# A change to a kernel

A Trainium2 kernel in raw Bass. Each change is traced through the code before it is run; then its result is given, and at the end why.

## The inputs

From the reference program:

~~~python
kernel_name = 'mk_adaln_attn_ffn_d2_seqx_r8_2a09cc'
~~~

The reference program's inputs, by name, type and shape:

~~~text
x: float32 [32, 32, 256]
itok_B_1_198: int32 [32]
itok_B_0_7: int32 [32]
cond_1: float32 [32, 1]
itok_Bx257_0_4111: int32 [32, 257]
itok_B_37_3939: int32 [32]
L0_cond_weights: float32 [200, 32, 32]
L0_attn_ln_g: float32 [256]
L0_attn_ln_b: float32 [256]
L0_attn_Wq: float32 [256, 256]
L0_attn_bq: float32 [256]
L0_attn_Wk: float32 [256, 256]
L0_attn_bk: float32 [256]
L0_attn_Wv: float32 [256, 256]
L0_attn_bv: float32 [256]
L0_attn_Wo: float32 [256, 256]
L0_attn_bo: float32 [256]
L0_cond2_Wg: float32 [256, 1024]
L0_cond2_Wu: float32 [256, 1024]
L0_cond2_Wd: float32 [1024, 256]
L0_cond2_Ag: float32 [8, 256, 16]
L0_cond2_Bg: float32 [8, 16, 1024]
L0_cond2_Au: float32 [8, 256, 16]
L0_cond2_Bu: float32 [8, 16, 1024]
L0_cond2_Ad: float32 [8, 1024, 16]
L0_cond2_Bd: float32 [8, 16, 256]
L0_ffn_w_gate: float32 [1024, 256]
L0_ffn_w_up: float32 [1024, 256]
L0_ffn_w_down: float32 [256, 1024]
L1_cond_Wq: float32 [256, 256]
L1_cond_Wk: float32 [256, 256]
L1_cond_Wv: float32 [256, 256]
L1_cond_Wo: float32 [256, 256]
L1_attn_Wq: float32 [256, 256]
L1_attn_Wk: float32 [256, 256]
L1_attn_Wv: float32 [256, 256]
L1_attn_Wo: float32 [256, 256]
L1_attn_bank_weights: float32 [16, 4]
L1_attn_memories: float32 [4, 16, 16, 16]
L1_attn_memory_norms: float32 [4, 16, 16]
L1_cond2_Wq: float32 [256, 256]
L1_cond2_Wk: float32 [128, 256]
L1_cond2_Wv: float32 [128, 256]
L1_cond2_Wo: float32 [256, 256]
L1_cond2_q_norm_scale: float32 [32]
L1_cond2_k_norm_scale: float32 [32]
L1_cond2_k_blocks: float32 [4112, 4, 16, 32]
L1_cond2_v_blocks: float32 [4112, 4, 16, 32]
L1_ffn_Wr: float32 [16, 256]
L1_ffn_bias: float32 [16]
L1_ffn_Wg: float32 [16, 256, 128]
L1_ffn_Wu: float32 [16, 256, 128]
L1_ffn_Wd: float32 [16, 128, 256]
L1_ffn_sWg: float32 [256, 128]
L1_ffn_sWu: float32 [256, 128]
L1_ffn_sWd: float32 [128, 256]
~~~

## The kernel

This version passes the check below. Parts that the changes do not touch are left out, as marked.

~~~python
import itertools
from contextlib import ExitStack
import numpy as np
import concourse.bass as bass
from concourse import mybir
F32 = mybir.dt.float32
F32R = mybir.dt.float32r
I32 = mybir.dt.int32
U32 = mybir.dt.uint32
ALU = mybir.AluOpType
ACT = mybir.ActivationFunctionType
AXX = mybir.AxisListType.X
P = 128
B, S, D = 32, 32, 256
T = B * S
KC = D // P
NT = T // P
HALF = T // 2
NH, HD = 16, 16
HID = 1024
NAD, RANK = 8, 16
NBANK = 4
NE = 16
GRP, PHD = 4, 32
BLK, WIN, NSLOT = 16, 128, 257
NKEY = WIN + S
NU = (NKEY + BLK - 1) // BLK + 1
# ... lines 28 to 30 left out
NOVER = 15
N_TILE = 16 + NOVER
MOE_W = 3 * D
LOW = 3
ROW = D + 2
# ... lines 36 to 80 left out
def rows(v):
    return np.broadcast_to(v.reshape(1, -1), (P, v.size))
def layout(i):
# ... lines 84 to 93 left out
    for a in range(2):
        pick = np.arange(P) // HD % 2 == a
# ... lines 96 to 149 left out
    f["wP"] = np.concatenate([chunks(proj), np.concatenate([wo_k, np.zeros((P, KC, NE), wo_k.dtype)], axis=2).reshape(P, -1)],
                             axis=1)
# ... lines 152 to 160 left out
def program(nc, small_at, x_tok_d, x_feat_d, mix_table, small_d, ints_d, wA_d, wB_d, wF_d, wG_d, wL_d, wP_d,
            cache, wR_d, wE_d, out):
    new_kv = nc.dram_tensor("new_kv", [T, 2 * P], F32).ap()
    sorted_d = nc.dram_tensor("sorted", [N_TILE * P, ROW], F32).ap()
    chosen_d = nc.dram_tensor("chosen", [2 * T, D], F32).ap()
    MOE_COLS = (NE + 1) * MOE_W
    with ExitStack() as ctx:
        sems = {}
        def sem(name):
            if name not in sems:
                sems[name] = ctx.enter_context(nc.semaphore(name))
            return sems[name]
# ... lines 173 to 176 left out
        xT = sb("xT", KC * T)[:, :].rearrange("p (c t) -> p c t", c=KC)
        wbig = sb("wbig", wF_d.shape[1] + wG_d.shape[1])
        wbig_at = nc.sbuf_base - 4 * wbig.shape[1]
# ... lines 180 to 183 left out
        work = sb("work", 22016)
# ... lines 185 to 187 left out
        ps = ctx.enter_context(nc.psum_tensor("ps", [P, 8, 512], F32))
        def const(name):
            a, b = small_at[name]
            return small[:, a:b]
        def cut(t, at, n):
            return t[:, at:at + n]
# ... lines 194 to 238 left out
        def split_buf(name, base, at, cols):
            return nc.alloc_sbuf_tensor_at(name, [P, cols], F32R, offset=base + 4 * at)[:, :]
        n_int = ints_d.shape[1] - NT - 1 - 2 * NT
        token_id = ints[:, n_int:n_int + 2 * NT]
        no_token = ints[:, n_int + 2 * NT:n_int + 2 * NT + 1]
        blank = cut(wmid, 5504, ROW)
        xs = split_buf("x_split", work_at, 13312, 4096).rearrange("p (s c t) -> p s c t", s=2, c=KC)
        gus = split_buf("gate_up_split", work_at, 17408, 3072).rearrange("p (r s m n) -> p r s m n", r=2, s=2, m=6)
        dns = split_buf("down_split", work_at, 20480, 1536).rearrange("p (r s n) -> p r s n", r=2, s=2)
# ... lines 248 to 254 stand in the diff
        zs = [split_buf(name, work_at, at, 2048).rearrange("p (m t) -> p m t", m=2)
              for name, at in (("z_hi", 6656), ("z_lo", 0))]
# ... lines 257 to 263 left out
        class Attention:
# ... lines 265 to 271 left out
            def s(self, name):
                return sem("att_" + name)
            def wait(self, engine, name, count):
                engine.wait_ge(self.s(name), count + (0 if self.biased else ATT_TOTAL[name]))
            def tensor(self, pe):
                s, inp = self.s, self.inp
# ... lines 278 to 383 left out
            def vector(self, dve):
                s = self.s
                def keep_values(i):
# ... lines 387 to 391 left out
                    for a in range(2):
                        if self.biased:
                            for g in range(2):
                                ins = nc.vector.tensor_tensor(vpar[:, 2 * i + g, a, :, a * HD:(a + 1) * HD],
# ... lines 396 to 458 left out
            def scalar(self, act):
# ... lines 460 to 487 left out
                def place(g):
# ... lines 489 to 562 left out
                        shift(g)
# ... lines 564 to 570 stand in the diff
                self.add, self.out_to = add, out_to
# ... lines 572 to 577 stand in the diff
                if lora:
                    self.units = [(n, p) for n in range(2) for p in range(nj)]
                    self.splits = [j for n in range(2) for j in self.blocks]
                else:
                    self.units = [(n, p) for p in range(nj) for n in range(2)]
                    self.splits = self.blocks
# ... lines 584 to 586 left out
            def s(self, name):
                return sem("ffn_" + name)
# ... lines 589 to 600 left out
            def tensor(self, pe):
                s, inp = self.s, self.inp
# ... lines 603 to 608 left out
                                mm = nc.tensor.matmul(ps[:, (0, 6)[n] + m, :], self.lora["first"][m][:, k, :],
                                                      inp[:, k, n * HALF:(n + 1) * HALF], start=(k == 0), stop=(k == KC - 1))
# ... lines 611 to 668 left out
            def x_split_vector(self, dve, n):
                s = self.s
# ... lines 671 to 683 stand in the diff
                    self.wait(dve, "sum_done", n + 1)
                else:
                    self.wait(dve, "down_done", self.n_units - 1 + n)
                for oc in range(KC):
                    to = self.out_to[:, oc, n * HALF:(n + 1) * HALF]
# ... lines 689 to 744 left out
            def split_down(self, act, k):
# ... lines 746 to 748 left out
                nc.scalar.activation(self.dns[:, k % 2, 0, 0:self.dn_cols], self.down[:, j, :], ACT.Copy).then_inc(s("dn_hi"), 1)
            def schedule(self, i):
# ... lines 751 to 754 left out
                keep = lambda k: k if k is not None and k < self.n_splits else None
# ... lines 756 to 769 stand in the diff
                    for n, m in itertools.product(range(2), range(2)):
                        self.wait(act, "z_ready", 2 * n + m + 1)
                        nc.scalar.activation(zs[0][:, m, n * HALF:(n + 1) * HALF], zmid[2 * n + m], ACT.Copy)\
                            .then_inc(s("z_hi"), 1)
                for i, (n, p) in enumerate(self.units):
                    self.wait(act, "gate_done", i + 1)
                    if i >= 2:
                        self.wait(act, "h_ready", i - 1)
                    nc.scalar.activation(gated[:, i % 2, :], ps[:, 4 + 2 * (i % 2), :], ACT.Silu).then_inc(s("act_ready"), 1)
                    gu, dn = self.schedule(i)
                    if gu is not None:
                        self.split_gate_up(act, gu)
                    self.wait(act, "h_ready", i + 1)
                    if i >= 2:
                        self.wait(act, "down_done", i - 1)
                    nc.scalar.activation(hs[:, i % 2, 0, :], hid[:, i % 3, :], ACT.Copy).then_inc(s("h_hi"), 1)
                    if dn is not None:
                        self.split_down(act, dn)
                    if self.following and i == self.nj + 2:
                        self.following.x_split_scalar(act, 0)
                    if self.extra_scalar:
                        self.extra_scalar(act, i)
# ... lines 792 to 816 left out
        def tmp(n, rows=B):
            tmp_at[0] += n
            return work[0:rows, tmp_at[0] - n:tmp_at[0]]
        tab, first, tw, ulen, base, rr = tmp(NSLOT), tmp(NU), tmp(NU), tmp(1), tmp(1), tmp(1)
# ... lines 821 to 839 left out
        def prep_steps(dve):
            ts, tt, stt = nc.vector.tensor_scalar, nc.vector.tensor_tensor, nc.vector.scalar_tensor_tensor
# ... lines 842 to 912 left out
            bw, own = const("bw_all"), const("bw_own")
# ... lines 914 to 934 left out
        def prep_run(dve):
            steps = prep_steps(dve)
            done = [0]
            def run(n):
                for _ in range(n):
                    _, step = next(steps)
# ... lines 941 to 976 left out
        def lin_tensor(pe):
# ... lines 978 to 995 left out
            def spread(n, x):
# ... lines 997 to 1003 left out
                for i in range(2):
                    for q in range(2):
                        rows, r = slice(64 * q + 32 * c, 64 * q + 32 * c + 32), 2 * (x % 2) + i
# ... lines 1007 to 1067 left out
            dve.wait_ge(sem("sorted_blank"), 16)
# ... lines 1069 to 1148 left out
        newkv = cut(work, 8192, 2048).rearrange("p (g f) -> p g f", g=NT)
# ... lines 1150 to 1165 left out
        masks = split_buf("masks", wbig_at, page_free, B // 4 * NKEY).rearrange("p (q j) -> p q j", q=B // 4)
        token_r = split_buf("token_rows", wbig_at, page_free + B // 4 * NKEY, P)
# ... lines 1168 to 1174 stand in the diff
        LOGIT_BANK = 6
        gsc = small_buf(KC * PHD).rearrange("p (a f) -> p a f", a=2)
# ... lines 1177 to 1222 left out
            tt(o, o, ms.unsqueeze(3).to_broadcast([P, 4, heads, PHD]), ALU.mult).then_inc(sem("page_rot"), 1)
        def page_tensor(pe):
# ... lines 1225 to 1246 left out
                pe.wait_ge(sem("page_rot"), n + 3)
                pe.wait_ge(sem("page_v_raw"), 2)
# ... lines 1249 to 1259 left out
                    pe.wait_ge(sem("page_kT"), 2 * q4)
# ... lines 1261 to 1264 left out
                pe.wait_ge(sem("page_kT"), 2 * (b // 4) + 2)
# ... lines 1266 to 1307 left out
                mm.then_inc(sem("page_pv"), 1)
            def logits(q4):
                pe.wait_ge(sem("page_o"), q4 + 1)
                for k in range(KC):
                    mm = nc.tensor.matmul(ps[:, LOGIT_BANK, D + q4 * NE:D + (q4 + 1) * NE], oT[:, k, q4 * P:(q4 + 1) * P],
                                          page_wo[:, k, D:D + NE], start=(k == 0), stop=(k == KC - 1))
                mm.then_inc(sem("route_logit"), 1)
            pe.wait_ge(sem("fold_kept"), 2)
            keys(0)
            scores(0)
# ... lines 1318 to 1333 stand in the diff
            for name in ("k", "q"):
                for n in range(2):
                    rotate(dve, name, n)
            for n in range(2):
                dve.wait_ge(sem("page_qt"), 2 * n + 1)
                for g in range(GRP):
                    nc.vector.tensor_scalar(qmask[:, 16 * n:16 * n + 16, g, 0, :],
                                            ps[:, n, :].rearrange("p (b t) -> p b t", t=S),
                                            const("quad16")[:, g:g + 1], None, ALU.mult).then_inc(sem("page_qm"), 1)
            def before(b):
# ... lines 1344 to 1346 left out
            def after(b):
                dve.wait_ge(sem("page_exp"), 2 * b + 2)
                nc.vector.reciprocal(pst[:, b, 4:6], pst[:, b, 2:4]).then_inc(sem("page_rec"), 1)
                dve.wait_ge(sem("page_rec"), b + 1)
                r = pst[:, b, 4:6].unsqueeze(2)
                if b % 4 == 0 and b:
                    dve.wait_ge(sem("page_lturned"), b // 4)
                x = pex[:, b % 3]
                tt(plast[:, :, b % 4, :], x[:, :, P:NKEY], r.to_broadcast([P, 2, S]), ALU.mult).then_inc(sem("page_norm"), 1)
                tt(x[:, :, 0:P], x[:, :, 0:P], r.to_broadcast([P, 2, P]), ALU.mult).then_inc(sem("page_norm"), 1)
            def keep(b):
                dve.wait_ge(sem("page_turned"), b + 1)
                if b % 4 == 0 and b:
# ... lines 1360 to 1365 stand in the diff
                if 1 <= b <= B:
# ... lines 1367 to 1372 stand in the diff
                got = ps[:, bank + 2 * n:bank + 2 * n + 2, :].rearrange("p b (g x) -> p (b g) x", g=2)
                i = n + (0 if name == "k" else 2)
                nc.scalar.activation(raw.rearrange("p g k f -> p g (k f)"), got[:, :, 0:heads * PHD],
                                     ACT.Copy).then_inc(sem("page_raw"), 1)
# ... lines 1377 to 1381 left out
                                         ACT.Copy).then_inc(sem("page_v_raw"), 1)
# ... lines 1383 to 1386 left out
            act.wait_ge(sem("sorted_blank"), 16)
# ... lines 1388 to 1401 left out
            act.wait_ge(sem("page_rot"), 4)
# ... lines 1403 to 1411 left out
                    act.wait_ge(sem("page_pv"), q4 - 1)
# ... lines 1413 to 1415 left out
                act.wait_ge(sem("page_pv"), q4 + 1)
# ... lines 1417 to 1423 left out
                    act.wait_ge(sem("page_new"), 32)
# ... lines 1425 to 1427 left out
                    .then_inc(sem("page_kT"), 1)
                nc.scalar.activation(kT[:, :, P:NKEY], ps[:, 1, 0:P].rearrange("p (b j) -> p b j", b=4), ACT.Copy)\
                    .then_inc(sem("page_kT"), 1)
            keep_keys(0)
            for b in range(B):
# ... lines 1433 to 1436 left out
                for a in range(2):
                    nc.scalar.activation(pex[:, b % 3, a, :], ps[:, 2 + b % 2, a * NKEY:(a + 1) * NKEY], ACT.Exp,
                                         bias=pst[:, b, a:a + 1], accum_out=pst[:, b, 2 + a:3 + a])\
# ... lines 1440 to 1457 stand in the diff
        bidxu = int_buf(64).rearrange("p (g x) -> p g x", g=NT)
# ... lines 1459 to 1468 stand in the diff
        x_tile = cut(wbig, 0, N_TILE * ROW).rearrange("p (t f) -> p t f", t=N_TILE)
        homes = [(wmid, 2048 + MOE_W * k) for k in range(5)] + [(wbig, 8000 + MOE_W * k) for k in range(2)]
# ... lines 1471 to 1475 left out
        unit = cut(work, 512, 256).rearrange("p (r f) -> p r f", r=2)
# ... lines 1477 to 1521 stand in the diff
                        mm = nc.tensor.matmul(ps[:, WO_BANK[n][c], :], page_wo[:, k, c * P:(c + 1) * P],
# ... lines 1523 to 1614 stand in the diff
            nc.vector.tensor_copy(over_w, jw).then_inc(sem("route_place"), 1)
# ... lines 1616 to 1688 left out
        def experts_scalar(act):
            for t in range(N_TILE + 1):
# ... lines 1691 to 1695 left out
                if t >= 1:
                    u = t - 1
                    act.wait_ge(sem("tile_down"), u + 1)
                    if u == 0:
                        act.wait_ge(sem("sent"), 16 * 2 * NT)
                    if u >= 8 and u % 4 == 0:
# ... lines 1702 to 1731 stand in the diff
        att_b.beside_vector = lin_first_vector
# ... lines 1733 to 1742 left out
        wguE, wdE = [shared[:, a:a + n * w].rearrange("p (k n) -> p k n", k=n) for a, n, w in ((0, 2 * KC, P), (2 * D, 1, D))]
        lora = {"first": [ag, au], "down_second": bd[:, 0, :]}
        state = {}
# ... lines 1746 to 1757 left out
            nc.tensor.matmul(ps[:, 3, 64:64 + 3 * B * NWR], row("ones"), spread.rearrange("p k b s -> p (k b s)"),
                             start=True, stop=True).then_inc(sem("prep_spread"), 1)
# ... lines 1760 to 1766 left out
        def gather(dst, table, rows, bound=None):
# ... lines 1768 to 1776 left out
        ffn_a = Gated([], xT, wguA, wdA, HID // P, ("att_out", 0), "ld_wF", ("att_pv_done", NT), ("att_pv_done", NT),
                      lora=lora, out_to=yT, extra_tensor=prep_tensor, extra_vector=prep_vector(0))
# ... lines 1779 to 1786 stand in the diff
            sp.dma_start(ints[:, :], ints_d).then_inc(sem("ld_ints"), 16)
            sp.dma_start(x_tok.rearrange("p g f -> p (g f)"), x_tok_d).then_inc(sem("ld_x_tok"), 16)
            sp.dma_start(small[:, 0:n_early], small_d[:, 0:n_early]).then_inc(sem("ld_early"), 16)
            for pair in range(NT // 2):
                sp.wait_ge(sem(f"mix_gather{pair}"), 32)
                if pair == 1:
                    sp.dma_start(wmid[:, 0:2048], wA_d).then_inc(sem("ld_wA"), 16)
            sp.dma_start(small[:, n_early:], small_d[:, n_early:]).then_inc(sem("ld_small"), 16)
# ... lines 1795 to 1798 left out
            for i in range(pieces):
                sp.wait_ge(sem("att_scores_done"), i + 1)
                sp.dma_start(wbig[:, cuts[i]:cuts[i + 1]], wF_d[:, cuts[i]:cuts[i + 1]]).then_inc(sem("ld_wF"), 16)
            sp.wait_ge(sem("att_scores_done"), 4)
            sp.dma_start(wbig[:, n:n + wG_d.shape[1]], wG_d).then_inc(sem("ld_wG"), 16)
            sp.dma_start(wmid[:, 2048:4096], wB_d).then_inc(sem("ld_late"), 16)
            sp.dma_start(wmid[:, 4096:4096 + wL_d.shape[1]], wL_d).then_inc(sem("ld_late"), 16)
            sp.dma_start(wrt[:, :], wR_d).then_inc(sem("ld_late"), 16)
            sp.wait_ge(sem("att_out"), ATT_TOTAL["out"])
            sp.dma_start(sorted_d.rearrange("(t p) f -> p t f", p=P),
# ... lines 1809 to 1824 stand in the diff
                sp.dma_start(x_tile[:, t, :], sorted_d.rearrange("(t p) f -> p t f", p=P)[:, t, :]).then_inc(sem(f"x_read{n}"), 16)
            sp.wait_ge(sem("route_place"), 3)
            sp.wait_ge(sem("ffn_out"), moe.count("out", 4))
            for j in range(NOVER):
                if j >= 3:
                    sp.wait_ge(sem(f"w_over{j % 3}"), 16 * (j // 3))
                row = nc.sync.value_load(over_w[0:1, j:j + 1], min_val=0, max_val=NE * P)
                sp.dma_start(w_over[j], wE_d[bass.ds(row, P), :]).then_inc(sem(f"w_over{j % 3}"), 16)
# ... lines 1833 to 1845 left out
        def _(pool):
# ... lines 1847 to 1860 left out
            pool.wait_ge(sem("page_new"), 32)
# ... lines 1862 to 1866 left out
                    pool.wait_ge(sem("page_pv"), q4 - 1)
# ... lines 1868 to 1870 left out
            pool.wait_ge(sem("page_rot"), 2)
            for n, t in enumerate(order):
# ... lines 1873 to 1875 left out
                gather(kv[:, t, :], new_kv, new_rowi[:, t:t + 1], T - 1).then_inc(sem(f"overlay{q4 % 4}"), 16)
                if n % 5 == 4 and n >= 10:
                    last_values(n // 5 - 2)
# ... lines 1879 to 1884 stand in the diff
            act.wait_ge(sem("masks"), 1)
            z = zeros.unsqueeze(1).to_broadcast([P, 8, 512])
            nc.scalar.activation(vpar.rearrange("p g a h d -> p g (a h d)"), z, ACT.Copy).then_inc(sem("zeroed"), 1)
            nc.scalar.activation(pdiag.rearrange("p r h q -> p (r h q)").rearrange("p (k x) -> p k x", k=8), z, ACT.Copy)\
# ... lines 1889 to 1904 left out
        def _(dve):
# ... lines 1906 to 1960 left out
        def _(pe):
# ... lines 1962 to 2006 left out
~~~

## The check

Each version is built for the chip and then run in the instruction-level simulator with its race detector on. The run must end, and the outputs must be finite and agree with the reference within bounds. A version can fail by a data race, a semaphore race, a deadlock, NaN or inf, wrong values, a read of memory that it has not written, or a refusal by the build. The simulator fills memory that was never written with NaN and refuses most reads of bytes that still belong to an earlier tile.

## Change 1, to the kernel above

~~~diff
--- before.py
+++ after.py
@@ -248,7 +248,7 @@
         hs = split_buf("hidden_split", wmid_at, 0, 2048).rearrange("p (r s t) -> p r s t", r=2, s=2)
         xs_e = split_buf("x_split_shared", wbig_at, 0, 4096).rearrange("p (s c t) -> p s c t", s=2, c=KC)
         gus_e = split_buf("gate_up_split_shared", wbig_at, 4096, 3072).rearrange("p (r s m n) -> p r s m n", r=2, s=2, m=6)
-        dns_e = split_buf("down_split_shared", wbig_at, 8000, 1536).rearrange("p (r s n) -> p r s n", r=2, s=2)
+        dns_e = split_buf("down_split_shared", wbig_at, 12544, 512).rearrange("p (r s n) -> p r s n", r=1, s=2)
         THREE = ((0, 0), (0, 1), (1, 0))
         gated = cut(work, 4096, 1024).rearrange("p (r x) -> p r x", r=2)
         hid = cut(work, 5120, 1536).rearrange("p (r x) -> p r x", r=3)
@@ -564,7 +564,7 @@
         class Gated:
             def __init__(self, earlier, inp, gate_up, down, nj, in_ready, load, gu_free, dn_free, lora=None,
                          add=False, out_to=None, extra_tensor=None, extra_vector=None, extra_scalar=None, extra_gpsimd=None,
-                         splits=None):
+                         splits=None, source=None, split_ahead=False):
                 self.earlier, self.inp, self.gate_up, self.down, self.nj = earlier, inp, gate_up, down, nj
                 self.in_ready, self.load, self.lora = in_ready, load, lora
                 self.gu_free, self.dn_free = gu_free, dn_free
@@ -572,6 +572,8 @@
                 self.extra_tensor, self.extra_vector, self.extra_scalar = extra_tensor, extra_vector, extra_scalar
                 self.extra_gpsimd = extra_gpsimd
                 self.xs, self.gus, self.dns = splits or (xs, gus, dns)
+                self.source = source or (lambda n, c: inp[:, c, n * HALF:(n + 1) * HALF])
+                self.split_ahead = split_ahead
                 self.blocks = list(range(nj))
                 self.following = None
                 self.early = 0
@@ -671,13 +673,13 @@
                 h = slice(n * HALF, (n + 1) * HALF)
                 for c in range(KC):
                     self.wait(dve, "x_hi", 2 * n + c + 1)
-                    nc.vector.tensor_tensor(self.xs[:, 1, c, h], self.inp[:, c, h], self.xs[:, 0, c, h].bitcast(F32),
+                    nc.vector.tensor_tensor(self.xs[:, 1, c, h], self.source(n, c), self.xs[:, 0, c, h].bitcast(F32),
                                             ALU.subtract).then_inc(s("x_lo"), 1)
             def x_split_scalar(self, act, n):
                 h = slice(n * HALF, (n + 1) * HALF)
                 for c in range(KC):
                     act.wait_ge(sem(self.in_ready[0]), self.in_ready[1] + 2 * n + c + 1)
-                    nc.scalar.activation(self.xs[:, 0, c, h], self.inp[:, c, h], ACT.Copy).then_inc(self.s("x_hi"), 1)
+                    nc.scalar.activation(self.xs[:, 0, c, h], self.source(n, c), ACT.Copy).then_inc(self.s("x_hi"), 1)
             def keep_sums(self, dve, n):
                 s = self.s
                 if self.lora:
@@ -756,14 +758,17 @@
                 return keep(gu), keep(dn)
             def first_splits(self):
                 return (0, 1) if self.lora else (0,)
-            def scalar(self, act):
-                s = self.s
+            def first_weights(self, act):
                 act.wait_ge(sem(self.load), 48 if self.lora else 16)
                 act.wait_ge(sem(self.gu_free[0]), self.gu_free[1])
                 for k in self.first_splits():
                     self.split_gate_up(act, k)
                 act.wait_ge(sem(self.dn_free[0]), self.dn_free[1])
                 self.split_down(act, 0)
+            def scalar(self, act):
+                s = self.s
+                if not self.split_ahead:
+                    self.first_weights(act)
                 for n in range(self.early, 2):
                     self.x_split_scalar(act, n)
                 if self.lora:
@@ -1168,7 +1173,6 @@
         assert page_free + B // 4 * NKEY + P <= wbig.shape[1]
         pst = small_buf(B * 6).rearrange("p (b x) -> p b x", b=B)
         oT = cut(wmid, 3072, 2048).rearrange("p (h t) -> p h t", h=2)
-        cT = cut(work, 0, 2048).rearrange("p (c t) -> p c t", c=KC)
         page_w = cut(wpage, 0, 1024).rearrange("p (c o) -> p c o", c=KC)
         page_wo = cut(wpage, 1024, KC * (D + NE)).rearrange("p (c o) -> p c o", c=KC)
         wo_turned = cut(wmid, 2048, 512).rearrange("p (c k) -> p c k", c=KC)
@@ -1318,16 +1322,23 @@
             for b in range(B + 2):
                 if b + 1 < B:
                     scores(b + 1)
+                if b == B - 5:
+                    count_ranks(pe, 0)
+                if b == B - 1:
+                    token_rows(pe, 0)
                 if 1 <= b <= B:
                     turn(b - 1)
                 if b % 4 == 1 and b // 4 + 1 < B // 4:
                     keys(b // 4 + 1)
                 if b >= 4 and b % 4 == 0:
                     turn_last(b // 4 - 1)
+                if b == B:
+                    token_rows(pe, 1)
                 if b >= 4 and b % 4 == 1:
                     values(b // 4 - 1)
                 if b >= 4 and b % 4 == 3:
                     logits(b // 4 - 1)
+            token_rows(pe, 2)
             logits(B // 4 - 1)
         def page_vector(dve):
             tt = nc.vector.tensor_tensor
@@ -1360,6 +1371,7 @@
                     dve.wait_ge(sem("page_pv"), b // 4)
                 nc.vector.tensor_copy(pT[:, b % 4], ps[:, 4 + b % 2, 0:2 * P].rearrange("p (a q) -> p a q", a=2))\
                     .then_inc(sem("page_pT"), 1)
+            first = state["first_half"] = route_half(dve, 0)
             for b in range(B + 2):
                 if b < B:
                     before(b)
@@ -1367,6 +1379,8 @@
                     after(b - 1)
                 if b >= 2:
                     keep(b - 2)
+                for _ in range(0 if b < 17 or b >= B else 2 if b < 21 else 1 if b == 27 else 3):
+                    next(first, None)
         def page_scalar(act):
             def copies(name, n, bank, off):
                 heads, raw, sqr, _, _, _, _ = half_of(name, n)
@@ -1440,18 +1454,25 @@
                         .then_inc(sem("page_exp"), 1)
                 if b % 4 == 0 and b:
                     keep_last(b // 4 - 1)
+                if b == 20:
+                    act.wait_ge(sem("route_logit"), 4)
+                    nc.scalar.activation(logit[:, 0:4], ps[:, LOGIT_BANK, D:D + 64].rearrange("p (g e) -> p g e", g=4), ACT.Copy)\
+                        .then_inc(sem("route_exp"), 1)
                 if b % 4 == 2 and b // 4 + 1 < B // 4:
                     keep_keys(b // 4 + 1)
                 if b % 4 == 2 and b > 2:
                     keep_output(b // 4 - 1)
+                if b == 25:
+                    route_exponents(act, 0)
+            moe.first_weights(act)
             keep_last(B // 4 - 1)
+            keep_rows(act, 0)
             keep_output(B // 4 - 1)
         wr = wrt[:, :].rearrange("p (c e) -> p c e", c=KC)
         r0 = 2048
         logit = cut(work, r0, P).rearrange("p (g e) -> p g e", g=NT)
         prb = cut(work, r0 + 128, P).rearrange("p (g e) -> p g e", g=NT)
-        wgt = cut(work, r0 + 256, P).rearrange("p (g e) -> p g e", g=NT)
-        oh = cut(work, r0 + 384, P).rearrange("p (g e) -> p g e", g=NT)
+        pick = cut(work, r0 + 256, 2 * P).rearrange("p (c g e) -> p c g e", c=2, g=NT)
         best = cut(work, r0 + 512, 64).rearrange("p (g x) -> p g x", g=NT)
         bidx = cut(work, r0 + 576, 64).rearrange("p (g x) -> p g x", g=NT)
         rst = cut(work, r0 + 640, 64).rearrange("p (g x) -> p g x", g=NT)
@@ -1459,10 +1480,12 @@
         def after(n, t=work, top=[r0 + 704]):
             top[0] += n
             return cut(t, top[0] - n, n)
-        both, place, own = [after(P).rearrange("p (g e) -> p g e", g=NT) for _ in range(3)]
+        place = after(P).rearrange("p (g e) -> p g e", g=NT)
+        own = after(P).rearrange("p (c g e) -> p c g e", c=2, g=4)
         before = after(P)
         placef = after(2 * NT).rearrange("p (c g) -> p c g", c=2)
-        ebase, dbase, n128, tiles, ahead, delta = [after(NE) for _ in range(6)]
+        ebase, dbase, n128, delta, second_at, second_delta = [after(NE) for _ in range(6)]
+        tiles, ahead, upto = [[after(NE) for _ in range(2)] for _ in range(3)]
         placei = int_buf(2 * NT).rearrange("p (c g) -> p c g", c=2)
         over_w = int_buf(NOVER)
         rows_of = [cut(work, 6656 + c * NT * ROW, NT * ROW).rearrange("p (g f) -> p g f", g=NT) for c in range(2)]
@@ -1477,45 +1500,53 @@
         unit_h = cut(work, 768, 256).rearrange("p (r f) -> p r f", r=2)
         y_tile = cut(work, 6656, 2048).rearrange("p (r f) -> p r f", r=8)
         o_at = 1024
-        runs = [after((4 + NT) * NE).rearrange("p (g e) -> p g e", e=NE) for _ in range(2)]
-        ROUTE_BIASED, ROUTE_SHIFTED, ROUTE_PICKED, ROUTE_UPTO = 9, 19, 31, 35
-        ROW_BANK, WO_BANK = (4, 5, 7, LOGIT_BANK), ((0, 1), (3, 2))
+        runs = [t.rearrange("p (r g e) -> p r g e", r=3, e=NE) for t in (cut(work, 0, 18 * NE), after(18 * NE))]
+        ROUTE_BIASED, ROUTE_SHIFTED, ROUTE_UPTO = (8, 5), (14, 11), (24, 21)
+        ROW_BANK, WO_BANK = (0, 1, 4, 5), ((7, LOGIT_BANK), (3, 2))
         pairs_lt = after(NE * NE).rearrange("p (a b) -> p a b", a=NE)
-        steps7 = after(NE * 7).rearrange("p (e k) -> p e k", e=NE)
+        behind = cut(work, 288, NE * NE).rearrange("p (a b) -> p a b", a=NE)
+        steps7 = cut(work, 288, NE * 7).rearrange("p (e k) -> p e k", e=NE)
+        rank_of = [ps[:, 1 + h, P:P + 64].rearrange("p (g e) -> p g e", g=4) for h in range(2)]
+        total_of = [ps[:, 1 + h, P + 64:P + 64 + NE] for h in range(2)]
+        RANKS_READ = 33
         over_t = cut(work, o_at, NOVER * NE).rearrange("p (j e) -> p j e", j=NOVER)
         over_oh = cut(work, o_at + 256, NOVER * NE).rearrange("p (j e) -> p j e", j=NOVER)
         over_b = cut(work, o_at + 496, NOVER * NE).rearrange("p (j e) -> p j e", j=NOVER)
-        upto, jw = cut(work, o_at + 736, NE), cut(work, o_at + 752, NOVER)
+        jw = cut(work, o_at + 736, NOVER)
         chosen = cut(wbig, 0, 2 * T * D // P).rearrange("p (g c f) -> p g c f", g=NT, c=2)
+        def token_rows(pe, g):
+            b = ROW_BANK[g // 2]
+            if g == 0:
+                pe.wait_ge(sem("page_kT"), 2 * (B // 4))
+            if g == 2:
+                pe.wait_ge(sem("route_step0"), RANKS_READ)
+            for k in range(KC):
+                mm = nc.tensor.matmul(ps[:, b, (g % 2) * D:(g % 2 + 1) * D], oT[:, k, g * P:(g + 1) * P], page_wo[:, k, 0:D],
+                                      start=(k == 0), stop=(k == KC - 1))
+            if g % 2 == 1:
+                mm.then_inc(sem("rows_made"), 1)
+        def count_ranks(pe, h):
+            pe.wait_ge(sem(f"route_step{h}"), ROUTE_UPTO[h])
+            if h == 0:
+                pe.wait_ge(sem("page_kT"), 2 * (B // 4))
+            first = runs[0][:, 2]
+            nc.tensor.matmul(rank_of[h], before, runs[h][:, 0, 2:6], start=True, stop=False)
+            nc.tensor.matmul(rank_of[h], const("ones"), runs[h][:, 2, 1:5], start=False, stop=(h == 0))
+            if h == 1:
+                nc.tensor.matmul(rank_of[h], const("ones"), first[:, 5:6].to_broadcast([P, 4, NE]), start=False, stop=True)
+                nc.tensor.matmul(total_of[h], const("ones"), first[:, 5], start=True, stop=False)
+            nc.tensor.matmul(total_of[h], const("ones"), runs[h][:, 2, 5], start=(h == 0), stop=True)\
+                .then_inc(sem("route_rank"), 1)
         def route_tensor(pe):
-            def rows(g):
-                b = ROW_BANK[g // 2]
-                if b == LOGIT_BANK:
-                    pe.wait_ge(sem("route_step"), ROUTE_BIASED)
-                for k in range(KC):
-                    mm = nc.tensor.matmul(ps[:, b, (g % 2) * D:(g % 2 + 1) * D], oT[:, k, g * P:(g + 1) * P], page_wo[:, k, 0:D],
-                                          start=(k == 0), stop=(k == KC - 1))
-                if g % 2 == 1:
-                    mm.then_inc(sem("rows_made"), 1)
-            def within_group():
-                pe.wait_ge(sem("route_step"), ROUTE_PICKED)
-                nc.tensor.matmul(ps[:, 2, P:2 * P], before, both.rearrange("p g e -> p (g e)"), start=True, stop=False)
-            def other_groups():
-                pe.wait_ge(sem("route_step"), ROUTE_UPTO)
-                upto_g = runs[1]
-                nc.tensor.matmul(ps[:, 2, P:2 * P], const("ones"), upto_g[:, 3:3 + NT, :].rearrange("p g e -> p (g e)"),
-                                 start=False, stop=True)
-                nc.tensor.matmul(ps[:, 2, 2 * P:2 * P + NE], const("ones"), upto_g[:, 3 + NT, :], start=True, stop=True)\
-                    .then_inc(sem("route_rank"), 1)
-            for g in range(5):
-                rows(g)
-            within_group()
-            rows(5)
-            other_groups()
-            rows(6)
-            rows(7)
+            for g in range(3, 6):
+                token_rows(pe, g)
+            count_ranks(pe, 1)
+            token_rows(pe, 6)
+            token_rows(pe, 7)
             for n in range(2):
                 for c in range(KC):
+                    if WO_BANK[n][c] == LOGIT_BANK:
+                        pe.wait_ge(sem("route_step1"), ROUTE_BIASED[1])
                     if WO_BANK[n][c] == 2:
                         pe.wait_ge(sem("route_place"), 2)
                     for k in range(KC):
@@ -1523,92 +1554,178 @@
                                               oT[:, k, n * HALF:(n + 1) * HALF], start=(k == 0), stop=(k == KC - 1))
                     mm.then_inc(sem("page_wo"), 1)
             pe.wait_ge(sem("rows_kept"), 8)
+        def route_half(dve, h):
+            tt, ts, stt = nc.vector.tensor_tensor, nc.vector.tensor_scalar, nc.vector.scalar_tensor_tensor
+            reduce = nc.vector.tensor_reduce
+            g = slice(4 * h, 4 * h + 4)
+            each = range(4 * h, 4 * h + 4)
+            e16 = const("e16")
+            bc = lambda a: a.unsqueeze(2).to_broadcast([P, 4, NE])
+            over_experts = lambda a: a.unsqueeze(1).to_broadcast([P, 4, NE])
+            step = [4 * h]
+            def done(ins):
+                ins.then_inc(sem(f"route_step{h}"), 1)
+                step[0] += 1
+            def settled():
+                dve.wait_ge(sem(f"route_step{h}"), step[0])
+            if h == 0:
+                done(nc.vector.memset(runs[0][:, :, 0:2], 0.0))
+                yield
+                done(nc.vector.memset(runs[1][:, :, 0:2], 0.0))
+                yield
+                done(ts(before, const("jnum")[:, 0:P], const("slot_at"), None, ALU.is_gt))
+                yield
+                done(ts(ebase, e16, float(P), None, ALU.mult))
+                yield
+                done(ts(dbase, e16, -float(P), float(P * (NE - 1)), ALU.mult, ALU.add))
+                yield
+                done(tt(pairs_lt, e16.unsqueeze(1).to_broadcast([P, NE, NE]), e16.unsqueeze(2).to_broadcast([P, NE, NE]), ALU.is_lt))
+                yield
+                settled()
+                done(ts(pairs_lt, pairs_lt, float(P), None, ALU.mult))
+                yield
+                yield
+            if h == 0:
+                dve.wait_ge(sem("route_exp"), 1)
+            else:
+                dve.wait_ge(sem("route_logit"), NT)
+            source = logit[:, g] if h == 0 else ps[:, LOGIT_BANK, D + 64:D + P].rearrange("p (g e) -> p g e", g=4)
+            done(tt(logit[:, g], source, over_experts(const("rbias")), ALU.add))
+            assert step[0] == ROUTE_BIASED[h]
+            yield
+            settled()
+            for n in each:
+                done(nc.vector.max(best[:, n, :], logit[:, n, :]))
+                if n % 2:
+                    yield
+            settled()
+            done(tt(prb[:, g], logit[:, g], bc(best[:, g, 0]), ALU.subtract))
+            yield
+            done(tt(rst[:, g, 0:2], best[:, g, 0:2], best[:, g, 0:1].to_broadcast([P, 4, 2]), ALU.subtract))
+            assert step[0] == ROUTE_SHIFTED[h]
+            yield
+            for n in each:
+                done(nc.vector.max_index(bidxu[:, n, :].bitcast(U32), best[:, n, :], logit[:, n, :]))
+                if n % 2:
+                    yield
+            settled()
+            done(nc.vector.tensor_copy(bidx[:, g], bidxu[:, g]))
+            yield
+            settled()
+            for c in range(2):
+                done(tt(pick[:, c, g], over_experts(e16), bc(bidx[:, g, c]), ALU.is_equal))
+                yield
+            settled()
+            done(tt(runs[h][:, 0, 2:6], pick[:, 0, g], pick[:, 1, g], ALU.add))
+            yield
+            settled()
+            done(tt(runs[h][:, 1, 2:6], runs[h][:, 0, 2:6], runs[h][:, 0, 1:5], ALU.add))
+            yield
+            settled()
+            done(tt(runs[h][:, 2, 2:6], runs[h][:, 1, 2:6], runs[h][:, 1, 0:4], ALU.add))
+            assert step[0] == ROUTE_UPTO[h]
+            yield
+            dve.wait_ge(sem("route_exp"), 2 * h + 3)
+            done(reduce(rst[:, g, 2], prb[:, g], AXX, ALU.add))
+            yield
+            settled()
+            done(stt(rst[:, g, 3], rst[:, g, 2], 1e-9, rst[:, g, 0], ALU.mult, ALU.add))
+            yield
+            settled()
+            done(tt(rst[:, g, 3], rst[:, g, 3], rst[:, g, 1], ALU.add))
+            yield
+            settled()
+            done(nc.vector.reciprocal(rst[:, g, 4], rst[:, g, 3]))
+            yield
+            if h == 0:
+                yield
+            if h == 1:
+                settled()
+                for c in range(2):
+                    done(tt(rows_of[c][:, g, D], rst[:, g, c], rst[:, g, 4], ALU.mult))
+            dve.wait_ge(sem("route_rank"), h + 1)
+            over, later = own[:, 0], own[:, 1]
+            done(ts(n128, total_of[h], 1.0 / P, None, ALU.mult))
+            yield
+            settled()
+            done(tt(steps7, n128.unsqueeze(2).to_broadcast([P, NE, 7]), e16[:, 1:8].unsqueeze(1).to_broadcast([P, NE, 7]),
+                    ALU.is_gt))
+            done(ts(over, rank_of[h], float(P), None, ALU.is_ge))
+            yield
+            settled()
+            done(reduce(tiles[h], steps7, AXX, ALU.add))
+            done(tt(place[:, g], rank_of[h], over_experts(ebase), ALU.add))
+            assert h or step[0] == RANKS_READ
+            yield
+            if h == 1:
+                settled()
+                done(tt(tiles[1], tiles[1], tiles[0], ALU.subtract))
+                done(tt(later, rank_of[1], over_experts(second_at), ALU.is_ge))
+            settled()
+            done(tt(behind, pairs_lt, tiles[h].unsqueeze(1).to_broadcast([P, NE, NE]), ALU.mult))
+            if h == 1:
+                done(tt(over, over, over_experts(delta), ALU.mult))
+            yield
+            settled()
+            done(reduce(ahead[h], behind, AXX, ALU.add))
+            if h == 1:
+                done(tt(place[:, g], place[:, g], over, ALU.add))
+            yield
+            settled()
+            if h == 0:
+                done(tt(delta, ahead[0], dbase, ALU.add))
+                yield
+                done(stt(upto[0], tiles[0], float(P), ahead[0], ALU.mult, ALU.add))
+                yield
+                done(ts(second_at, tiles[0], float(P), float(P), ALU.mult, ALU.add))
+                yield
+                settled()
+                done(tt(over, over, over_experts(delta), ALU.mult))
+                yield
+                settled()
+                done(tt(place[:, g], place[:, g], over, ALU.add))
+                yield
+            else:
+                done(stt(second_delta, ahead[1], upto[0][:, NE - 1:NE], upto[0], ALU.add, ALU.subtract))
+                settled()
+                done(tt(later, later, over_experts(second_delta), ALU.mult))
+                settled()
+                done(tt(place[:, g], place[:, g], later, ALU.add))
+            settled()
+            done(tt(own, place[:, g].unsqueeze(1).to_broadcast([P, 2, 4, NE]), pick[:, :, g], ALU.mult))
+            yield
+            settled()
+            done(reduce(placef[:, :, g], own, AXX, ALU.add))
+            yield
+            settled()
+            nc.vector.tensor_copy(placei[:, :, g], placef[:, :, g]).then_inc(sem("route_place"), 1)
+            state["route_step"] = step[0]
         def route_vector(dve):
-            tt, ts = nc.vector.tensor_tensor, nc.vector.tensor_scalar
-            bc = lambda a: a.unsqueeze(2).to_broadcast([P, NT, NE])
-            step = [0]
-            def step_done(ins):
-                ins.then_inc(sem("route_step"), 1)
-                step[0] += 1
-            def link(ins):
-                step_done(ins)
-                dve.wait_ge(sem("route_step"), step[0])
-            e16 = const("e16")
-            for buf in runs:
-                step_done(nc.vector.memset(buf[:, 0:4, :].rearrange("p g e -> p (g e)"), 0.0))
-            step_done(ts(before, const("jnum")[:, 0:P], const("slot_at"), None, ALU.is_gt))
-            step_done(ts(ebase, e16, float(P), None, ALU.mult))
-            step_done(ts(dbase, e16, -float(P), float(P * (NE - 1)), ALU.mult, ALU.add))
-            step_done(tt(pairs_lt, e16.unsqueeze(1).to_broadcast([P, NE, NE]), e16.unsqueeze(2).to_broadcast([P, NE, NE]), ALU.is_lt))
             for c in range(2):
-                step_done(nc.vector.tensor_copy(rows_of[c][:, :, D + 1].bitcast(I32), token_id[:, c * NT:(c + 1) * NT]))
-            dve.wait_ge(sem("route_logit"), B // 4)
-            link(tt(logit, ps[:, LOGIT_BANK, D:D + P].rearrange("p (g e) -> p g e", g=NT),
-                    const("rbias").unsqueeze(1).to_broadcast([P, NT, NE]), ALU.add))
-            assert step[0] == ROUTE_BIASED
-            for g in range(NT):
-                step_done(nc.vector.max(best[:, g, :], logit[:, g, :]))
-            dve.wait_ge(sem("route_step"), step[0])
-            step_done(tt(prb, logit, bc(best[:, :, 0]), ALU.subtract))
-            step_done(tt(rst[:, :, 0:2], best[:, :, 0:2], best[:, :, 0:1].to_broadcast([P, NT, 2]), ALU.subtract))
-            assert step[0] == ROUTE_SHIFTED
-            for g in range(NT):
-                step_done(nc.vector.max_index(bidxu[:, g, :].bitcast(U32), best[:, g, :], logit[:, g, :]))
-            dve.wait_ge(sem("route_step"), step[0])
-            link(nc.vector.tensor_copy(bidx, bidxu))
-            e3 = e16.unsqueeze(1).to_broadcast([P, NT, NE])
-            step_done(tt(oh, e3, bc(bidx[:, :, 0]), ALU.is_equal))
-            link(tt(wgt, e3, bc(bidx[:, :, 1]), ALU.is_equal))
-            step_done(tt(both, wgt, oh, ALU.add))
-            assert step[0] == ROUTE_PICKED
-            link(tt(runs[0][:, 4:4 + NT, :], wgt, oh, ALU.add))
-            link(tt(runs[1][:, 4:4 + NT, :], runs[0][:, 4:4 + NT, :], runs[0][:, 3:3 + NT, :], ALU.add))
-            link(tt(runs[0][:, 4:4 + NT, :], runs[1][:, 4:4 + NT, :], runs[1][:, 2:2 + NT, :], ALU.add))
-            step_done(tt(runs[1][:, 4:4 + NT, :], runs[0][:, 4:4 + NT, :], runs[0][:, 0:NT, :], ALU.add))
-            assert step[0] == ROUTE_UPTO
-            dve.wait_ge(sem("route_exp"), 2)
-            link(nc.vector.tensor_reduce(rst[:, :, 2], prb, AXX, ALU.add))
-            link(nc.vector.scalar_tensor_tensor(rst[:, :, 3], rst[:, :, 2], 1e-9, rst[:, :, 0], ALU.mult, ALU.add))
-            link(tt(rst[:, :, 3], rst[:, :, 3], rst[:, :, 1], ALU.add))
-            link(nc.vector.reciprocal(rst[:, :, 4], rst[:, :, 3]))
+                nc.vector.tensor_copy(rows_of[c][:, :, D + 1].bitcast(I32), token_id[:, c * NT:(c + 1) * NT])\
+                    .then_inc(sem("route_step1"), 1)
             for c in range(2):
-                step_done(tt(rows_of[c][:, :, D], rst[:, :, c], rst[:, :, 4], ALU.mult))
-            dve.wait_ge(sem("route_rank"), 1)
-            rank = ps[:, 2, P:2 * P].rearrange("p (g e) -> p g e", g=NT)
-            over_experts = lambda a: a.unsqueeze(1).to_broadcast([P, NT, NE])
-            step_done(ts(own, rank, float(P), None, ALU.is_ge))
-            step_done(tt(place, rank, over_experts(ebase), ALU.add))
-            link(ts(n128, ps[:, 2, 2 * P:2 * P + NE], 1.0 / P, None, ALU.mult))
-            link(tt(steps7, n128.unsqueeze(2).to_broadcast([P, NE, 7]), e16[:, 1:8].unsqueeze(1).to_broadcast([P, NE, 7]),
-                    ALU.is_gt))
-            link(nc.vector.tensor_reduce(tiles, steps7, AXX, ALU.add))
-            link(tt(pairs_lt, pairs_lt, tiles.unsqueeze(1).to_broadcast([P, NE, NE]), ALU.mult))
-            link(nc.vector.tensor_reduce(ahead, pairs_lt, AXX, ALU.add))
-            link(nc.vector.scalar_tensor_tensor(delta, ahead, float(P), dbase, ALU.mult, ALU.add))
-            link(tt(own, own, over_experts(delta), ALU.mult))
-            link(tt(place, place, own, ALU.add))
-            for c, pick in enumerate((oh, wgt)):
-                link(tt(own, place, pick, ALU.mult))
-                link(nc.vector.tensor_reduce(placef[:, c], own, AXX, ALU.add))
-                nc.vector.tensor_copy(placei[:, c], placef[:, c]).then_inc(sem("route_place"), 1)
-            state["route_step"] = step[0]
-            for n in range(2):
-                for c in range(KC):
-                    dve.wait_ge(sem("page_wo"), 2 * n + c + 1)
-                    nc.vector.tensor_copy(cT[:, c, n * HALF:(n + 1) * HALF], ps[:, WO_BANK[n][c], :]).then_inc(sem("page_out"), 1)
+                nc.vector.tensor_tensor(rows_of[c][:, 0:4, D], rst[:, 0:4, c], rst[:, 0:4, 4], ALU.mult)\
+                    .then_inc(sem("route_step1"), 1)
+            for _ in state["first_half"]:
+                pass
+            for _ in route_half(dve, 1):
+                pass
         def over_vector(dve):
             tt, ts = nc.vector.tensor_tensor, nc.vector.tensor_scalar
             step = [state["route_step"]]
             def link(ins):
-                ins.then_inc(sem("route_step"), 1)
+                ins.then_inc(sem("route_step1"), 1)
                 step[0] += 1
-                dve.wait_ge(sem("route_step"), step[0])
+                dve.wait_ge(sem("route_step1"), step[0])
             by_tile = lambda a: a.unsqueeze(1).to_broadcast([P, NOVER, NE])
-            number = const("e16")[:, 0:NOVER].unsqueeze(2).to_broadcast([P, NOVER, NE])
-            link(tt(upto, ahead, tiles, ALU.add))
-            link(tt(over_oh, by_tile(ahead), number, ALU.is_le))
-            link(tt(over_b, by_tile(upto), number, ALU.is_le))
-            link(tt(over_oh, over_oh, over_b, ALU.subtract))
+            number = ebase[:, 0:NOVER].unsqueeze(2).to_broadcast([P, NOVER, NE])
+            link(ts(ahead[1], ahead[1], upto[0][:, NE - 1:NE], None, ALU.add))
+            link(nc.vector.scalar_tensor_tensor(upto[1], tiles[1], float(P), ahead[1], ALU.mult, ALU.add))
+            link(tt(over_oh, by_tile(ahead[0]), number, ALU.is_le))
+            for edge, sign in ((upto[0], ALU.subtract), (ahead[1], ALU.add), (upto[1], ALU.subtract)):
+                link(tt(over_b, by_tile(edge), number, ALU.is_le))
+                link(tt(over_oh, over_oh, over_b, sign))
             link(tt(over_t, over_oh, by_tile(const("e16")), ALU.mult))
             link(nc.vector.tensor_reduce(jw, over_t, AXX, ALU.add))
             link(ts(jw, jw, float(P), const("slot_at"), ALU.mult, ALU.add))
@@ -1702,30 +1819,41 @@
                         act.wait_ge(sem(f"y_sent{u // 4 % 2}"), 64 * (u // 8))
                     nc.scalar.activation(y_tile[:, u % 8, :], ps[:, 4 + u % 2, 0:D], ACT.Copy, scale=tile_x(u)[:, D:D + 1])\
                         .then_inc(sem("tile_y"), 1)
+        def send_half(pool, h):
+            if h == 0:
+                pool.wait_ge(sem("sorted_blank"), 16)
+                pool.wait_ge(sem("route_step1"), 4)
+            pool.wait_ge(sem("route_place"), h + 1)
+            for b in (2 * h, 2 * h + 1):
+                for c in range(2):
+                    pool.wait_ge(sem("rows_kept"), 2 * b + c + 1)
+                    for g in (2 * b, 2 * b + 1):
+                        nc.gpsimd.indirect_dma_start(
+                            sorted_d, bass.IndirectOffsetOnAxis(ap=placei[:, c, g:g + 1].bitcast(U32), axis=0),
+                            rows_of[c][:, g, :], None).then_inc(sem("sent"), 16)
         def experts_gpsimd(pool):
             send = nc.gpsimd.indirect_dma_start
             by = lambda rows: bass.IndirectOffsetOnAxis(ap=rows.bitcast(U32), axis=0)
-            pool.wait_ge(sem("sorted_blank"), 16)
-            for c in range(2):
-                pool.wait_ge(sem("route_place"), c + 1)
-                for g in range(NT):
-                    if g % 2 == 0:
-                        pool.wait_ge(sem("rows_kept"), g + c + 1)
-                    send(sorted_d, by(placei[:, c, g:g + 1]), rows_of[c][:, g, :], None).then_inc(sem("sent"), 16)
             for t in range(N_TILE):
                 pool.wait_ge(sem("tile_y"), t + 1)
                 send(chosen_d, by(tile_x(t)[:, D + 1:ROW]), y_tile[:, t % 8, :], None, bounds_check=2 * T - 1, oob_is_err=False)\
                     .then_inc(sem(f"y_sent{t // 4 % 2}"), 16)
+        def route_exponents(act, h):
+            g = slice(4 * h, 4 * h + 4)
+            act.wait_ge(sem(f"route_step{h}"), ROUTE_SHIFTED[h])
+            nc.scalar.activation(prb[:, g], prb[:, g], ACT.Exp).then_inc(sem("route_exp"), 1)
+            nc.scalar.activation(rst[:, g, 0:2], rst[:, g, 0:2], ACT.Exp).then_inc(sem("route_exp"), 1)
+        def keep_rows(act, b):
+            act.wait_ge(sem("rows_made"), b + 1)
+            for c in range(2):
+                nc.scalar.activation(rows_of[c][:, 2 * b:2 * b + 2, 0:D],
+                                     ps[:, ROW_BANK[b], :].rearrange("p (g f) -> p g f", g=2), ACT.Copy)\
+                    .then_inc(sem("rows_kept"), 1)
         def route_scalar(act):
-            act.wait_ge(sem("route_step"), ROUTE_SHIFTED)
-            nc.scalar.activation(prb, prb, ACT.Exp).then_inc(sem("route_exp"), 1)
-            nc.scalar.activation(rst[:, :, 0:2], rst[:, :, 0:2], ACT.Exp).then_inc(sem("route_exp"), 1)
-            for b in range(4):
-                act.wait_ge(sem("rows_made"), b + 1)
-                for c in range(2):
-                    nc.scalar.activation(rows_of[c][:, 2 * b:2 * b + 2, 0:D],
-                                         ps[:, ROW_BANK[b], :].rearrange("p (g f) -> p g f", g=2), ACT.Copy)\
-                        .then_inc(sem("rows_kept"), 1)
+            keep_rows(act, 1)
+            route_exponents(act, 1)
+            keep_rows(act, 2)
+            keep_rows(act, 3)
         att_a = Attention(xnT, 0, ("mix_out", 0), ("ld_wA", 16), True, xT)
         att_b = Attention(xT, 2048, ("ffn_out", 4), ("ld_late", 48), False, yT)
         att_b.beside_tensor = lambda pe, c: lin_query(pe, 0, c)
@@ -1779,8 +1907,8 @@
         ffn_b = Gated([ffn_a], yT, wguB, wdB, HID // P, ("ffn_out", 0), "ld_wG", ("ffn_up_done", 15), ("ffn_down_done", 15),
                       add=True, out_to=xT, extra_vector=prep_vector(UNITS), extra_scalar=angles_scalar, extra_gpsimd=cached_rows)
         ffn_a.following, ffn_b.early = ffn_b, 1
-        moe = Gated([ffn_a, ffn_b], cT, wguE, wdE, 1, ("page_out", 0), "ld_wE", ("page_pv", B // 4), ("page_pv", B // 4),
-                    add=True, out_to=xT, splits=(xs_e, gus_e, dns_e))
+        moe = Gated([ffn_a, ffn_b], None, wguE, wdE, 1, ("page_wo", 0), "ld_wE", ("page_pv", B // 4 - 1), ("page_pv", B // 4 - 1),
+                    add=True, out_to=xT, splits=(xs_e, gus_e, dns_e), source=lambda n, c: ps[:, WO_BANK[n][c], :], split_ahead=True)
         block = ctx.enter_context(nc.Block())
         @block.sync
         def _(sp):
@@ -1809,16 +1937,16 @@
                          blank.unsqueeze(1).to_broadcast([P, N_TILE, ROW])).then_inc(sem("sorted_blank"), 16)
             sp.wait_ge(sem("ffn_out"), 8)
             sp.dma_start(wpage, wP_d).then_inc(sem("ld_wP"), 16)
+            for n in range(2):
+                sp.wait_ge(sem("page_rot"), n + 1)
+                sp.wait_ge(sem("page_v_raw"), n + 1)
+                sp.dma_start(new_kv[n * HALF:(n + 1) * HALF, :].rearrange("(g p) f -> p g f", p=P),
+                             newkv[:, 4 * n:4 * n + 4, :]).then_inc(sem("page_new"), 16)
             sp.wait_ge(sem("lin_scaled"), 16)
             sp.wait_ge(sem("lin_mem"), 4)
             by_expert = wE_d.rearrange("(e p) f -> p e f", p=P)
             sp.dma_start(w_high, by_expert[:, LOW:NE + 1, :]).then_inc(sem("ld_wE"), 16)
             sp.dma_start(w_low, by_expert[:, 0:LOW, :]).then_inc(sem("ld_wE_low"), 16)
-            for n in range(2):
-                sp.wait_ge(sem("page_rot"), n + 1)
-                sp.wait_ge(sem("page_v_raw"), n + 1)
-                sp.dma_start(new_kv[n * HALF:(n + 1) * HALF, :].rearrange("(g p) f -> p g f", p=P),
-                             newkv[:, 4 * n:4 * n + 4, :]).then_inc(sem("page_new"), 16)
             sp.wait_ge(sem("sent"), 16 * 2 * NT)
             sp.wait_ge(sem("ffn_up_done"), moe.count("up_done", 2))
             for n, t in enumerate((slice(0, 4), slice(4, NE), slice(NE, N_TILE))):
@@ -1879,6 +2007,8 @@
             last_values(B // 4 - 2)
             last_values(B // 4 - 1)
             moe.gpsimd(pool)
+            send_half(pool, 0)
+            send_half(pool, 1)
             experts_gpsimd(pool)
         @block.scalar
         def _(act):
~~~

### Trace

1. The diff, hunk by hunk.
- `dns_e` moves from wbig 8000..9536 to 12544..13056 and becomes r=1.
- `Gated` gains `source` and `split_ahead`. `x_split_*` read `self.source(n, c)`, and `first_weights` is split out of `scalar`.
- `cT` is dropped (work 0..2048).
- The page tensor loop gains `count_ranks(pe, 0)` at b=27, `token_rows` 0 at b=31, 1 at b=32, and 2 after the loop.
- The page vector loop steps `route_half(dve, 0)` from b=17. The page scalar part gains a logit copy at b=20, exponents at b=25, `first_weights` and `keep_rows(act, 0)`.
- Route buffers, banks (`ROW_BANK` 0,1,4,5; `WO_BANK` (7,6),(3,2)) and step constants change. Routing is done in halves.
- Sends are split by half. `moe` reads PSUM after `page_wo`. The SP queue issues `page_new` before `ld_wE`.

2. Step counts, first half. Memsets 1 and 2, before 3, ebase 4, dbase 5, pairs_lt 6 and 7, logit 8 = `ROUTE_BIASED[0]`. Four max ops reach 12, prb 13, rst 14 = SHIFTED. Four max_index ops reach 18, bidx 19, pick 21, runs 24 = UPTO. Then reduce, stt, tt and reciprocal reach 28, n128 29, steps7 and over 31, tiles and place 33 = `RANKS_READ`. Second half from 4: 5, then 9, 10, 11, then 15, 16, 18, 21. All agree. The base of 4 is the two token_id copies and two weight products in `route_vector`.

3. Does the interleave deadlock? The calls to next are 8 (b=17..20), 18 (21..26), 1 (27), 12 (28..31), 39 in all. The generator has 38 yields and the 39th call runs the final copy. Yield 9 (b=21) needs `route_exp` 1, from ACT at b=20, which needs `route_logit` 4, from logits(3) at PE b=19. Yield 21 (b=25) gives step 24. Yield 22 (b=25) needs `route_exp` 3, from ACT b=25, which needs step 14 from DVE b=22. PE b=27 waits for step 24 and `page_kT` 16, the latter from keep_keys(7) at ACT b=26. DVE b=27 yield 27 waits for `route_rank` 1, which PE b=27 gives before turn(26). DVE at b=27 needs only turn(25) for keep(25). No cycle.

4. The tail. ACT: first_weights, keep_last(7), keep_rows(0), keep_output(7). keep_rows(0) waits for `rows_made` 1, from token_rows(1) at PE b=32, issued before values(7) at b=33. That order is served. token_rows(2) waits for step 33, reached at DVE b=28. `ld_wE` now follows `page_new`, whose conditions come from page_rot and page_v_raw, earlier than the page loop. It closes.

5. Banks 0 and 1. keep_keys reads `ps[:, 1, 0:P]`, and PE waits for `page_kT` 16 before touching 0 or 1. Rank 0 lives in bank 1, columns 128..208. token_rows(2) overwrites that bank only after step 33, after DVE's last read. The Trainium skill's PSUM page says a new start clears the bits of the whole bank; rank 0's group is finished when total 0 starts, and in half 1 the three rank matmuls precede the total pair. Nothing accumulates across a clear.

6. Bank 6. ACT reads columns 256..320 at b=20. logits(4) at PE b=23 waits for `page_o` 5, from keep_output(4) at ACT b=22, after the copy in ACT's FIFO. Could PE put something else in columns 0..256 meanwhile? The banks of turn_last and values are left out. If turn_last uses it, turn_last(5) is at b=24, behind later exps. If values used it, values(4) at b=21 would be ordered only after keep_last(4), which precedes the copy on ACT. The deciding lines are not printed, so this stays a risk. WO into bank 6 waits for `ROUTE_BIASED[1]` = 5, after DVE's read.

7. Other WO banks. Bank 2 waits for `route_place` 2, after rank 1 is consumed. Banks 7 and 3 follow page_o 8 and the last exps. ACT reads each bank on `page_wo` 2n+c+1 and DVE follows on `x_hi`, so the two readers are ordered. Rows in 0,1,4,5 are covered by `rows_kept` 8. Gate unit 1 in banks 6 and 7 comes after unit 0, which consumes the x_lo of n=0.

8. `first_weights` at `page_pv` 7. kv is indexed `kv[:, t, :]` with 256 columns. If it starts wbig, sequences 28..31 occupy 7168..8192 and gus_e ends at 4096+3072 = 7168, so values(7) is untouched. dns_e ends at 13056. Masks and token_r may lie under it; their reader is scores, and ACT has already run exp(31), which needs scores(31). With nj=1 only k=0 occurs, so r=1 suffices (2*256 = 512). kv's start is left out.

9. Work space. runs[0] is 0..288 (3*6*16), behind 288..544, steps7 288..400 inside behind. Tiles reads steps7 before behind is written, with `settled()` between. The `after` allocations run from 2752 to 3888, below gated at 4096. Page-phase users of work 0..544, 2048..3888 and the row buffers are left out; only newkv 8192..10240 is visible, and its DMA completed before `page_new` 32, on which ACT waited.

10. Arithmetic. Prefix: row 1 adds neighbours, row 2 adds distance two, so slot 5 is the total of four groups; slots 0 and 1 are zeroed. Expert e, rank r≥128: r+128e+ahead0−128e+1920, so r=128 gives 2048+ahead0. For r≥128(1+t0), second_delta adds ahead1+U−upto0, giving 2048+U+ahead1 at the boundary. over_vector selects the same tiles with edges ahead0, upto0, U+ahead1, U+ahead1+128*tiles1 against ebase = 128j. These match.

11. Same-engine hazards. The Trainium skill's Vector page says the DRAIN does not make read-after-write safe; each dependent op has `settled()` on its count. The cross-half reads (tiles[0], delta, upto[0], second_at) are covered since DVE waited for step 42 of `route_step0`. rst[:, :, 4] at step 28 is covered likewise.

12. Sends. Half 0 waits for sorted_blank, `route_step1` 4 (ids and weights), `route_place` 1, and rows_kept 2b+c+1; keep_rows(b) gives 2b+1 and 2b+2. Half 1's weights precede place 2. SP's `route_place` 3 is 2 plus over_w's one. `page_out` has no printed user left.

13. Weighing. No certain fault appears. The riskiest new access is ACT's early read of bank 6 at b=20, closed against logits(4) by `pe.wait_ge(sem("page_o"), q4 + 1)`. Remaining doubt lies in unprinted page buffer and bank placement, where a race would be the failure. The forecast is a pass.

Verdict before the run: it passes the check (chance of passing: 68 in 100).

### Result

The version passed the check. It also gave the right result on a Trainium2 chip.

## Why change 1 passed

A near version failed with a data race:

~~~text
RaceCondition: Single-core race (core 0)
WRITE(wbig) without proper synchronization with prior op READ(down_split_shared_55) which is Pool instruction #194, but this WRITE is only synchronized with Pool instructions through #193. The current op is SDMA packets on HWDGE queue of SP (qSPDynamicHW) engines 0,1,2,3,4,5,6,7,8,9,10,11,12,13,14,15 (#21 on engine 0).
Prior Instruction I-870 :  PL TensorTensor wait:S[ffn_dn_hi]>=25 out=[dt.float32r@down_split_shared_55_set+384:[[1536, 128], [1, 256]]] in=[dt.float32@work_set+21760:[[22016, 128], [1, 256]], dt.float32@down_split_shared_55_set:[[1536, 128], [1, 256]]] op=AluOpType.subtract  update:S[ffn_dn_lo]++1
[cut]
~~~

From that version to this one:

~~~diff
--- before.py
+++ after.py
@@ -249,5 +249,5 @@
         xs_e = split_buf("x_split_shared", wbig_at, 0, 4096).rearrange("p (s c t) -> p s c t", s=2, c=KC)
         gus_e = split_buf("gate_up_split_shared", wbig_at, 4096, 3072).rearrange("p (r s m n) -> p r s m n", r=2, s=2, m=6)
-        dns_e = split_buf("down_split_shared", wbig_at, 5632, 1536).rearrange("p (r s n) -> p r s n", r=2, s=2)
+        dns_e = split_buf("down_split_shared", wbig_at, 12544, 512).rearrange("p (r s n) -> p r s n", r=1, s=2)
         THREE = ((0, 0), (0, 1), (1, 0))
         gated = cut(work, 4096, 1024).rearrange("p (r x) -> p r x", r=2)
~~~

In this version `dns_e` has r=1 and sits at 12544, so it covers wbig columns 12544 to 13056. The later views of wbig with printed columns are `x_tile`, 0 to 31 × 258 = 7998, `chosen`, 0 to 4096, and the two `homes` blocks, 8000 to 9536. None of them reaches it. With nj = 1 only k = 0 is split, so one slot of 2 × 256 columns is enough.

The near version put `dns_e` at 5632 to 7168, inside `x_tile`. Before writing `x_tile`, SP waits for `sent` and for `moe.count("up_done", 2)`. Those up matmuls are finished with `xs_e` and `gus_e`, but nothing in that count says that the down weights have been split or read.

The message shows this: the Pool subtract that reads `down_split_shared` and raises `ffn_dn_lo` is #194, while the DMA is ordered only through #193. The writer is likely the `x_tile[:, t, :]` load. The down matmul's read would likely be exposed too (not run).

The kernel before the change had `dns_e` at 8000, past the end of `x_tile`. The deciding rule comes from the message and the code: a DMA that reuses bytes must be ordered after every reader, and `up_done` does not cover readers of `dns_e`.

The trace in hindsight. The forecast was right. Steps 2, 3, 9 and 10 recount correctly: 39 calls against 38 yields, the step constants, 2752 to 3888, and the 2048 offsets. Step 8 came nearest to the near version's fault. It placed `dns_e` up to 13056 and compared it with kv, the masks and token_r, but never with `x_tile`, which ends at 7998, or with the wait on `up_done`. Step 13 ranked bank 6 as the riskiest access instead. Steps 6, 8 and 9 rested partly on left-out lines: the banks of turn_last and values, the start of kv and the page buffers in work. The simulator pass shows no race there in the simulated run.

To carry over. When a split buffer is moved inside a shared region, list every later DMA into those columns and check that its waits cover the last reader of that very buffer; a count for the up matmuls does not cover the down weights.
